# A change to a kernel

A Trainium2 kernel in raw Bass. Each change is traced through the code before it is run; then its result is given, and at the end why.

## The inputs

The reference program's inputs, by name, type and shape:

~~~text
L0_attn_x: float32 [4, 512, 128]
L0_attn_w_qkv: float32 [128, 384]
L0_attn_w_proj: float32 [128, 128]
L0_ffn_Wg: float32 [8, 128, 128]
L0_ffn_Wu: float32 [8, 128, 128]
L0_ffn_Wd: float32 [8, 128, 128]
L0_ffn_Wr: float32 [128, 8]
L0_ffn_temperature: float32 [1]
L1_attn_Wq: float32 [128, 128]
L1_attn_bq: float32 [128]
L1_attn_Wk: float32 [128, 128]
L1_attn_bk: float32 [128]
L1_attn_Wv: float32 [128, 128]
L1_attn_bv: float32 [128]
L1_attn_Wo: float32 [128, 128]
L1_attn_bo: float32 [128]
L1_ffn_router_w: float32 [32, 128]
L1_ffn_router_bias: float32 [32]
L1_ffn_gate_w: float32 [32, 128, 128]
L1_ffn_up_w: float32 [32, 128, 128]
L1_ffn_down_w: float32 [32, 128, 128]
L1_ffn_sgate_w: float32 [512, 128]
L1_ffn_sup_w: float32 [512, 128]
L1_ffn_sdown_w: float32 [128, 512]
~~~

## The kernel

This version passes the check below. Parts that the changes do not touch are left out, as marked.

~~~python
import math
from contextlib import ExitStack
import numpy as np
import concourse.bass as bass
from concourse import mybir
F32 = mybir.dt.float32
F32R = mybir.dt.float32r
U32 = mybir.dt.uint32
I32 = mybir.dt.int32
ALU = mybir.AluOpType
ACT = mybir.ActivationFunctionType
AX = mybir.AxisListType.X
P = 128
class Signal:
    def __init__(self, sem, step=1):
        self.sem, self.step, self.base = sem, step, 0
        self.inc = sem, step
    def __call__(self, n):
        return self.sem, self.base + n * self.step
    def ends(self, n):
        self.base += n * self.step
def build(nc, a, out):
    B, S, D = a["x"].shape
    T = B * S
    NT = T // P
    TB = S // P
    GW = 4 * P
    NG = T // GW
    PE, DVE, SCL, POOL, SP = nc.tensor, nc.vector, nc.scalar, nc.gpsimd, nc.sync
    with ExitStack() as ctx:
        def sb(name, shape, dt=F32, scope=ctx):
            return scope.enter_context(nc.sbuf_tensor(name, shape, dt))
        def signal(name, step=1):
            return Signal(ctx.enter_context(nc.semaphore(name)), step)
        banks = ctx.enter_context(nc.psum_tensor("banks", [P, 8, 512], F32))
        bank = [banks[:, n, :] for n in range(8)]
        x = sb("x", [P, NT, D])
        ROW = D + 12
# ... lines 39 to 41 left out
        ident = sb("ident", [P, P])
# ... lines 43 to 47 left out
        ones, before = sb("ones", [P, P]), sb("before", [P, P])
# ... lines 49 to 62 left out
        def load_x(g):
            SP.dma_start(x[:, 4 * g:4 * g + 4, :], xr[:, 4 * g:4 * g + 4, :]).then_inc(*x_loaded[g].inc)
# ... lines 65 to 82 left out
        def constants():
            POOL.memset(ident[:, :], 0.0).then_inc(*pool_const.inc)
# ... lines 85 to 136 left out
        def keep_busy(n, b):
            for _ in range(n):
                PE.matmul(b[:, 0:3 * D], ident[:, :], wqkv[:, :], start=True, stop=True)
        def keep_warm(n, b):
            for _ in range(n):
                PE.matmul(b[:, 0:P], ident[:, :], ident[:, :], start=True, stop=True)
        var_ready, rstd_ready, xn_ready = signal("var_ready"), signal("rstd_ready"), signal("xn_ready")
        xT_transposed, xT_ready = signal("xT_transposed"), signal("xT_ready")
        class Norm:
            def __init__(self, first, turn=None):
                self.first, self.turn = first, turn or range(first, first + NG)
# ... lines 148 to 161 left out
            def normalise(self, g):
                DVE.wait_ge(*rstd_ready(self.first + g + 1))
                if self.first:
                    DVE.wait_ge(*norms[self.first // NG - 1].transposed(g))
                for t in range(4 * g, 4 * g + 4):
                    last = DVE.tensor_scalar(xn[:, t, :], x[:, t, :], mv[:, t, 0:1], rstd[:, t:t + 1], ALU.subtract, ALU.mult)
                last.then_inc(*xn_ready.inc)
            def transposes(self, g):
                PE.wait_ge(*xn_ready(self.first + g + 1))
                if self.turn[g]:
                    PE.wait_ge(*xT_ready(self.turn[g]))
                for t in range(4):
                    last = PE.transpose(bank[6][:, t * P:(t + 1) * P], xn[:, 4 * g + t, :], ident[:, :])
                last.then_inc(*xT_transposed.inc)
            def copy(self, g):
                SCL.wait_ge(*self.transposed(g))
                SCL.copy(xnT[:, g * GW:(g + 1) * GW], bank[6][:, :]).then_inc(*xT_ready.inc)
# ... lines 179 to 182 left out
        norms = [Norm(NG * n) for n in range(4)] + [Norm(16, (16, 17, 19, 21)), Norm(20, (18, 20, 22, 23))]
        x_high, x_low = sb("x_high", [P, T], F32R), sb("x_low", [P, T], F32R)
        class Expert:
            def __init__(self, name, scope=ctx):
                self.w = sb(f"w{name}", [P, 3, P], F32, scope)
                self.high, self.low = (sb(f"w_{n}{name}", [P, 2, P], F32R, scope) for n in ("high", "low"))
        kept = [Expert(f"{n}") for n in range(4)]
        sg = [sb(f"sg{p}", [P, GW]) for p in range(2)]
        hT = [sb(f"hT{p}", [P, GW]) for p in range(2)]
# ... lines 192 to 196 left out
        gate_done, up_done, down_done = signal("gate_done"), signal("up_done"), signal("down_done")
        silu_done, hidden_done, added = signal("silu_done"), signal("hidden_done"), signal("added")
# ... lines 199 to 206 left out
        class FFN0:
            E = 8
            PARTS = ((0, 1), (1, 2), (2, NG))
# ... lines 210 to 228 left out
            def route(n):
                lo, hi = FFN0.PARTS[n]
                ids, N = slice(4 * lo, 4 * hi), 4 * (hi - lo)
# ... lines 232 to 274 left out
        NE, TOPK, SHARED = 32, 4, 4
        TILES = T * TOPK // P + NE - 1
        QUADS = (TILES + 3) // 4
        SLOT, GOAL_WEIGHT, WEIGHT = slice(D, D + TOPK), slice(D + TOPK, ROW), slice(D + 2 * TOPK, ROW)
        sorted_rows = nc.dram_tensor("sorted_rows", (NE * T, ROW), F32, kind="Internal").ap()
        expert_rows = nc.dram_tensor("expert_rows", (TOPK * T + 4 * QUADS * P, D), F32, kind="Internal").ap()
        zeroed = signal("zeroed", 16)
        def clear_sorted_rows():
            for c in range(NE * T // (16 * P)):
                SP.dma_start(sorted_rows[c * 16 * P:(c + 1) * 16 * P, :].rearrange("(p r) w -> p r w", r=16),
                             zeros[:, :].unsqueeze(1).broadcast_to([P, 16, ROW])).then_inc(*zeroed.inc)
        class Routed:
            loaded, down_loaded = [signal(f"routed_loaded{p}", 16) for p in range(2)], signal("routed_down_loaded", 16)
            high_ready, low_ready = signal("routed_high_ready"), signal("routed_low_ready")
            high, low = sb("routed_high", [P, NE, 2 * P], F32R), sb("routed_low", [P, NE, 2 * P], F32R)
            down = sb("routed_down", [P, NE, P])
        routed = Routed()
        def parts_of(home):
            flat, taken = home[:, :, :].rearrange("p e c -> p (e c)").bitcast(F32), [0]
            def part(*shape):
                start = taken[0]
                taken[0] += math.prod(shape)
                piece = flat[:, start:taken[0]]
                return piece if len(shape) == 1 else piece.rearrange("p (a b) -> p a b", b=shape[1])
            return part
        mask_ready, rank_mm, rows_ready, dispatched = signal("mask_ready"), signal("rank_mm"), signal("rows_ready"), signal("dispatched", 16)
        count_mm, tiles_ready, upto_mm, spread_ready, spread_mm, table_ready = (
            signal(n) for n in ("count_mm", "tiles_ready", "upto_mm", "spread_ready", "spread_mm", "table_ready"))
        tile_loaded, returned = ([signal(f"{n}{p}", 16) for p in range(m)] for n, m in (("tile_loaded", 3), ("returned", 6)))
        tT_mm, t_high_ready, t_low_ready, goal_ready = (signal(n) for n in ("tT_mm", "t_high_ready", "t_low_ready", "goal_ready"))
# ... lines 305 to 310 stand in the diff
        sp_register = [SP.alloc_register(f"sp_row{n}") for n in range(8)]
        z, hot, product, mask = (r[n] for n in "abcd")
        def product3(ps, expert, n, cols):
            PE.matmul(ps, expert.high[:, n, :], x_high[:, cols], start=True, stop=False)
            PE.matmul(ps, expert.high[:, n, :], x_low[:, cols], start=False, stop=False)
            return PE.matmul(ps, expert.low[:, n, :], x_high[:, cols], start=False, stop=True)
        class Sorted:
            def __init__(self, name, scope, norm, splits, steps, ins, outs, another):
                def own_sb(n, shape, dt=F32):
                    return sb(f"{n}_{name}", shape, dt, scope)
                self.own_sb, self.scope, self.norm, self.another = own_sb, scope, norm, another
                self.splits, self.first, self.steps, self.ins, self.outs = splits, steps, steps + 4 * SHARED, ins, outs
                self.expert_of, self.so_far = own_sb("expert_of", [P, NG, TOPK, 4]), own_sb("so_far", [P, NG + 1, NE])
                self.place, self.row_of = own_sb("place", [P, 4 * TOPK]), own_sb("row_of", [P, NG, 4 * TOPK], U32)
                self.column, self.tiles_of = own_sb("column", [32, 2]), own_sb("tiles_of", [32, 16])
                self.spread32 = product[0:32, :, :].rearrange("p t e -> p (t e)")[:, 0:2 * P].rearrange("p (c j) -> p c j", j=P)
                self.diagonal = hot[:, :, :].rearrange("p t e -> p (t e)")[:, 0:3 * P].rearrange("p (c j) -> p c j", j=P)
                self.chosen, self.opened = own_sb("chosen", [P, NE]), own_sb("opened", [P, NE])
                self.found, self.facts = own_sb("found", [P, 3, NE]), own_sb("facts", [P, 4])
                self.power, self.whole = own_sb("power", [P, 4, TOPK]), own_sb("whole", [P, 4, TOPK])
                self.table = own_sb("table", [1, 2, P], I32)
                self.expert_at, self.spare_at, self.valid = (own_sb(n, [P, P]) for n in ("expert_at", "spare_at", "valid"))
            VECTOR = ("variance", "normalised", "scores", "top", "hot", "counted", "weights", "rows")
            TABLES = ("count", "tiles", "table")
            SOON = dict(variance=0, normalised=1, transposes=2, copy=3, logits=3, split=4, scores=4, top=4, hot=5, counted=5,
                        exp=5, rank=5, weights=6, rows=6, low=7, count=7, tiles=8, table=9)
            SPREAD = dict(SOON, top=5, hot=6, counted=6, rank=6, weights=7, rows=7, low=9)
            def scalar_split(self, g):
                cols = slice(g * GW, (g + 1) * GW)
                SCL.wait_ge(*up_done(self.first // NG * (g + 1)))
                SCL.wait_ge(*self.norm.ready(g))
                SCL.copy(x_high[:, cols], xnT[:, cols]).then_inc(*x_high_ready.inc)
# ... lines 343 to 345 left out
            def pool_dispatch(self, g, power_after):
                POOL.wait_ge(*rows_ready(g + 1))
                for i in range(4 * TOPK):
                    if i == power_after and g < NG - 1:
                        self.norm.power(g + 1)
                    POOL.indirect_dma_start(sorted_rows, bass.IndirectOffsetOnAxis(self.row_of[:, g, i:i + 1], 0),
                                            rows_x[:, 4 * g + i % 4, :], None).then_inc(*dispatched.inc)
            def vector_group(self, g, updated):
                ts, ids = range(4 * g, 4 * g + 4), slice(4 * g, 4 * g + 4)
# ... lines 355 to 360 left out
                DV(DVE.tensor_tensor(zg, bank[7][:, 0:P].rearrange("p (t e) -> p t e", e=NE),
                                     rbias[:, :].unsqueeze(1).broadcast_to([P, 4, NE]), ALU.add))
# ... lines 363 to 365 left out
                DVE.tensor_tensor(power, top[:, ids, 0:TOPK], top[:, ids, 0:1].broadcast_to([P, 4, TOPK]), ALU.subtract).then_inc(*route_exp_in.inc)
# ... lines 367 to 375 left out
                DV(DVE.tensor_tensor(hot[:, :, :], iota_e[:, :].unsqueeze(1).broadcast_to([P, 4 * TOPK, NE]),
                                     experts.unsqueeze(2).broadcast_to([P, 4 * TOPK, NE]), ALU.is_equal))
# ... lines 378 to 406 left out
            def vector_low(self, g):
                cols = slice(g * GW, (g + 1) * GW)
                DVE.wait_ge(*x_high_ready(self.splits + g + 1))
                DVE.tensor_tensor(x_low[:, cols], xnT[:, cols], x_high[:, cols], ALU.subtract).then_inc(*sorted_low_ready.inc)
            def tensor_logits(self, g):
# ... lines 412 to 414 left out
                for t in range(4):
                    cols = slice((4 * g + t) * P, (4 * g + t + 1) * P)
                    last = PE.matmul(bank[7][:, t * NE:(t + 1) * NE], xnT[:, cols], Wr1[:, :], start=True, stop=True)
                last.then_inc(*logits_done.inc)
            def tensor_rank(self, g):
# ... lines 420 to 423 left out
                if g:
                    PE.wait_ge(*rows_ready(g))
                    PE.matmul(rank, ones[:, :], self.so_far[:, g, :].unsqueeze(1).broadcast_to([P, 4, NE]),
                              start=False, stop=False, skip_group_check=True)
                for t in range(3):
                    last = PE.matmul(rank[:, (t + 1) * NE:P], ones[:, :], mask[:, 4 * g + t, :].unsqueeze(1).broadcast_to([P, 3 - t, NE]),
                                     start=False, stop=t == 2, skip_group_check=True)
                last.then_inc(*rank_mm.inc)
            def vector_tables(self):
# ... lines 433 to 444 left out
                DV(DVE.tensor_tensor(chosen[:, :], opened[:, :], chosen[:, :], ALU.subtract))
                DVE.tensor_tensor(found[:, 0, :], iota_e[:, :], chosen[:, :], ALU.mult)
                DV(DVE.tensor_tensor(found[:, 1:3, :], bank[7][:, 32:96].rearrange("p (c e) -> p c e", e=NE),
                                     chosen[:, :].unsqueeze(1).broadcast_to([P, 2, NE]), ALU.mult))
                DV(DVE.tensor_reduce(out=facts[:, 0:3], in_=found[:, :, :], axis=AX, op=ALU.add))
                DV(DVE.tensor_scalar(facts[:, 3:4], own[:, :], facts[:, 1:2], float(P), ALU.subtract, ALU.mult))
                DVE.scalar_tensor_tensor(out=facts[:, 1:2], in0=facts[:, 0:1], scalar=float(T), in1=facts[:, 3:4], op0=ALU.mult, op1=ALU.add)
                DV(DVE.tensor_tensor(facts[:, 2:3], facts[:, 2:3], facts[:, 3:4], ALU.subtract))
                for n in range(3):
                    last = DVE.tensor_scalar(diagonal[:, n, :], ident[:, :], facts[:, n:n + 1], None, ALU.mult)
# ... lines 455 to 458 left out
                DVE.tensor_copy(self.table[0:1, :, :], spread[0:1, 0:2, :])
# ... lines 460 to 464 left out
            def tensor_tables(self):
                PE.wait_ge(*rows_ready(NG))
                PE.matmul(bank[7][0:32, 0:1], self.so_far[:, NG, :], ones[:, 0:1], start=True, stop=True).then_inc(*count_mm.inc)
# ... lines 468 to 470 left out
                PE.matmul(bank[7][:, 64:96], self.spread32[:, 0, :], ident[0:32, 0:32], start=True, stop=True).then_inc(*upto_mm.inc)
# ... lines 472 to 476 left out
            def scalar_shared(self, s):
                SCL.wait_ge(*gate_done(s + 1))
                if s > 1:
                    SCL.wait_ge(*hidden_done(s - 1))
                SCL.activation(sg[s % 2][:, :], bank[s % 2][:, :], ACT.Silu).then_inc(*silu_done.inc)
            def vector_shared(self, s):
                DVE.wait_ge(*silu_done(s + 1))
                DVE.wait_ge(*up_done(s + 1))
                if s > 1:
                    DVE.wait_ge(*down_done(s - 1))
                DVE.tensor_tensor(hT[s % 2][:, :], sg[s % 2][:, :], bank[2 + s % 2][:, :], ALU.mult).then_inc(*hidden_done.inc)
            def vector_shared_add(self, g):
                xg = x[:, 4 * g:4 * g + 4, :]
                DVE.wait_ge(*down_done(self.first + 4 * g + 4))
                DVE.scalar_tensor_tensor(out=xg, in0=bank[4 + g % 2][:, :].rearrange("p (j d) -> p j d", d=D), scalar=0.5,
                                         in1=xg, op0=ALU.mult, op1=ALU.add).then_inc(*shared_added.inc)
            def tensor_gate_up(self, s, experts, loads):
                g, e = divmod(s - self.first, SHARED)
                q, cols = s % 2, slice(g * GW, (g + 1) * GW)
# ... lines 496 to 501 left out
                product3(bank[q][:, :], experts[e], 0, cols).then_inc(*gate_done.inc)
                if s > 1:
                    PE.wait_ge(*hidden_done(s - 1))
                product3(bank[2 + q][:, :], experts[e], 1, cols).then_inc(*up_done.inc)
            def tensor_down(self, s, experts):
                g, e = divmod(s - self.first, SHARED)
                PE.wait_ge(*hidden_done(s + 1))
                if e == 0 and g > 1:
                    PE.wait_ge(*shared_added(g - 1))
                elif e == 0 and self.first:
                    PE.wait_ge(*scaled_done(self.first - 1 + g))
                for j in range(4):
                    last = PE.matmul(bank[4 + g % 2][:, j * P:(j + 1) * P], hT[s % 2][:, j * P:(j + 1) * P], experts[e].w[:, 2, :],
                                     start=e == j == 0, stop=e == j == SHARED - 1, skip_group_check=True)
                last.then_inc(*down_done.inc)
            def tiles(self):
                own_sb, table = self.own_sb, self.table
                tile = [own_sb(f"tile{p}", [P, 4, ROW]) for p in range(3)]
                goal = own_sb("goal", [P, 4 * QUADS], U32)
                match, both = own_sb("match", [P, 4, TOPK]), own_sb("both", [P, 4, 2, TOPK])
                part = [own_sb(f"part{p}", [P, 4, 2]) for p in range(3)]
                t_high, t_low = ([own_sb(f"t_{n}{p}", [P, GW], F32R) for p in range(2)] for n in ("high", "low"))
                h = [own_sb(f"h{p}", [P, GW]) for p in range(2)]
                y = [own_sb(f"y{p}", [P, GW]) for p in range(6)]
                back = [home.rearrange("p (t n d) -> p t n d", n=TOPK, d=D)
                        for home in (xnT[:, :], r_home[:, :, :, :].rearrange("p a t e -> p (a t e)"), x_high[:, :].bitcast(F32), x_low[:, :].bitcast(F32))]
                def tiles_of_quad(q):
                    return min(4, TILES - 4 * q)
# ... lines 530 to 535 stand in the diff
                    SP.wait_ge(*down_done(self.steps))
# ... lines 537 to 549 stand in the diff
                        SP.wait_ge(*returned[p](sum(tiles_of_quad(q) for q in range(p, QUADS, 6))))
                    for g in range(NG):
                        SP.dma_start(back[g].rearrange("p t n d -> p t (n d)"),
                                     expert_rows[g * TOPK * GW:(g + 1) * TOPK * GW, :].rearrange("(t p n) d -> p t (n d)", p=P, n=TOPK)
                                     ).then_inc(*back_loaded[g].inc)
# ... lines 555 to 686 stand in the diff
                scalar_engine()
                vector_engine()
                tensor_engine()
                self.pair = [home[:, :].rearrange("p (t d) -> p t d", d=D) for home in sg + hT]
                self.back, self.back_here = back, [s(1) for s in back_loaded]
                last_but_two = QUADS - 3
                self.all_but_last = returned[last_but_two % 6](4 * (last_but_two // 6 + 1))
                self.paired, self.combined = ([s(g + 1) for g in range(NG)] for s in (pair_added, combined))
                for s in (mask_ready, rank_mm, rows_ready, shared_added, combined, sorted_low_ready, pair_added):
                    s.ends(NG)
# ... lines 697 to 706 stand in the diff
                    s.ends(1)
            def pool_pair(self, g):
                POOL.wait_ge(*self.back_here[g])
                POOL.tensor_tensor(self.pair[g], self.back[g][:, :, 2, :], self.back[g][:, :, 3, :], ALU.add).then_inc(*pair_added.inc)
            def vector_combine(self, g):
                xg, b = x[:, 4 * g:4 * g + 4, :], self.back[g]
                DVE.wait_ge(*self.back_here[g])
                DV(DVE.tensor_tensor(xg, b[:, :, 0, :], xg, ALU.add))
                DV(DVE.tensor_tensor(xg, b[:, :, 1, :], xg, ALU.add))
                DVE.wait_ge(*self.paired[g])
                DVE.tensor_tensor(xg, self.pair[g], xg, ALU.add).then_inc(*combined.inc)
        def stage_ends(splits, steps, loads, ins, outs):
            for s in (x_high_ready, logits_done):
                s.ends(splits)
            for s in (gate_done, up_done, down_done, silu_done, hidden_done):
                s.ends(steps)
            for s in (w_high_ready, w_low_ready):
                s.ends(loads)
            for n in range(2):
                expert_loaded[n].ends(len(range(4 * n, min(loads, 4 * n + 4))))
            route_exp_in.ends(ins)
            route_exp_done.ends(outs)
        def load_experts(experts, source, n):
            for e, expert in enumerate(experts):
                SP.dma_start(expert.w[:, :, :], source[e:e + 1, :, :, :].rearrange("o p k n -> p (o k) n")).then_inc(*expert_loaded[n].inc)
        def high_part(expert, i):
            SCL.wait_ge(*expert_loaded[i // 4](4))
            SCL.copy(expert.high[:, :, :], expert.w[:, 0:2, :]).then_inc(*w_high_ready.inc)
        def low_part(expert, i):
            POOL.wait_ge(*w_high_ready(i + 1))
            POOL.tensor_tensor(expert.low[:, :, :], expert.w[:, 0:2, :], expert.high[:, :, :], ALU.subtract).then_inc(*w_low_ready.inc)
        def ffn0(updated, outer, norm, srt=None, following=None):
# ... lines 739 to 742 left out
            ys = [sb(f"ys{p}_{name}", [P, GW], F32, inner) for p in range(2)]
            fresh = experts[0:8] if first else experts[4:12]
            known = 0 if first else 4
            rows, STEPS = FFN0.E, NG * FFN0.E
            steps = STEPS + (4 * SHARED if srt else 0)
            fresh_loads = len(fresh)
            summed = [added(rows * (g + 1)) for g in range(NG)]
            POOL_ADDS = 12 if srt else STEPS
            def groups_at(s, piece):
                return [g for g in range(NG) if srt and s == rows * (g + 1) + (srt.SPREAD if g in (1, 2) else srt.SOON)[piece]]
            FOLLOWING = dict(statistics=1, normalised=4, transposes=5, copy=6)
            def following_at(s, piece):
                return [g for g in range(NG - 1) if following and s == rows * (g + 1) + FOLLOWING[piece]]
            def add(engine, s):
# ... lines 757 to 761 left out
                engine.tensor_tensor(xg, ys[s % 2][:, :].rearrange("p (j d) -> p j d", d=D), xg, ALU.add).then_inc(*added.inc)
            def sync_engine():
                if not first:
                    SP.wait_ge(*updated[-1])
# ... lines 766 to 770 left out
                if srt:
                    for c in range(8):
                        SP.dma_start(routed.down[:, 4 * c:4 * c + 4, :], a["ffn1_w"][4 + 4 * c:8 + 4 * c, :, 2, :]
                                     .rearrange("e k n -> k e n")).then_inc(*routed.down_loaded.inc)
            def pool_engine():
                def low(g):
                    cols = slice(g * GW, (g + 1) * GW)
                    POOL.wait_ge(*x_high_ready(g + 1))
                    POOL.tensor_tensor(x_low[:, cols], xnT[:, cols], x_high[:, cols], ALU.subtract).then_inc(*x_low_ready.inc)
# ... lines 780 to 790 left out
                for s in range(POOL_ADDS):
# ... lines 792 to 800 left out
                    for g in range(NG - 1):
                        if following and s == rows * (g + 1) + 1:
                            following.power(g)
                if srt:
                    POOL.wait_ge(*zeroed(NE))
                    for g, transfers in enumerate((6, 4, 3, 0)):
                        srt.pool_dispatch(g, transfers)
            def scalar_engine():
                if first:
                    SCL.activation(primed[:, :], off_center[:, :], ACT.Silu)
                norm.copy(0)
                SCL.wait_ge(*norm.ready(0))
                SCL.copy(x_high[:, 0:GW], xnT[:, 0:GW]).then_inc(*x_high_ready.inc)
# ... lines 814 to 817 left out
                norm.copy(1)
# ... lines 819 to 822 left out
                def scale(s):
# ... lines 824 to 826 left out
                    SCL.wait_ge(*down_done(s + 1))
                    if s > 1:
                        SCL.wait_ge(*added(s - 1))
                    for j in range(4):
                        t = 4 * g + j
                        last = SCL.mul(ys[s % 2][:, j * P:(j + 1) * P], bank[4 + s % 2][:, j * P:(j + 1) * P], wtab[:, t, e:e + 1])
                    last.then_inc(*scaled_done.inc)
                for s in range(steps):
                    if s < STEPS:
                        SCL.wait_ge(*gate_done(s + 1))
                        if s > 1:
                            SCL.wait_ge(*hidden_done(s - 1))
                        SCL.activation(sg[s % 2][:, :], bank[s % 2][:, :], ACT.Silu).then_inc(*silu_done.inc)
# ... lines 840 to 843 left out
                    if s in (4, 5):
                        norm.copy(s - 2)
                    for g in following_at(s, "copy"):
                        following.copy(g)
                    for g in groups_at(s, "copy"):
                        srt.norm.copy(g)
# ... lines 850 to 859 left out
            def vector_engine():
                def split(g):
                    cols = slice(g * GW, (g + 1) * GW)
                    DVE.wait_ge(*norm.ready(g))
                    DVE.tensor_copy(x_high[:, cols], xnT[:, cols]).then_inc(*x_high_ready.inc)
                def hidden(s):
                    DVE.wait_ge(*silu_done(s + 1))
                    DVE.wait_ge(*up_done(s + 1))
                    if s > 1:
                        DVE.wait_ge(*down_done(s - 1))
                    DVE.tensor_tensor(hT[s % 2][:, :], sg[s % 2][:, :], bank[2 + s % 2][:, :], ALU.mult).then_inc(*hidden_done.inc)
# ... lines 871 to 885 left out
                pieces = [srt.vector_group(g, summed) for g in range(NG)] if srt else []
# ... lines 887 to 921 left out
            def tensor_engine():
                def gate_up(s):
# ... lines 924 to 926 left out
                    q, cols = s % 2, slice(g * GW, (g + 1) * GW)
# ... lines 928 to 933 left out
                    product3(bank[q][:, :], experts[e], 0, cols).then_inc(*gate_done.inc)
                    if s > 1:
                        PE.wait_ge(*hidden_done(s - 1))
                    product3(bank[2 + q][:, :], experts[e], 1, cols).then_inc(*up_done.inc)
                def down(s):
                    if s >= STEPS:
                        return srt.tensor_down(s, experts[8:12])
                    PE.wait_ge(*hidden_done(s + 1))
# ... lines 942 to 946 left out
                    last.then_inc(*down_done.inc)
# ... lines 948 to 995 left out
        R = S // M
# ... lines 997 to 1000 left out
        def attn0(updated, scope, norm):
# ... lines 1002 to 1070 left out
            def pool_engine():
# ... lines 1072 to 1084 left out
                for c in range(8):
# ... lines 1086 to 1088 left out
                    POOL.wait_ge(*routed.loaded[c % 2](c // 2 + 1))
                    POOL.tensor_copy(routed.high[:, chunk, :], routed.low[:, chunk, :].bitcast(F32)).then_inc(*routed.high_ready.inc)
                    POOL.wait_ge(*routed.high_ready(c + 1))
                    POOL.tensor_tensor(routed.low[:, chunk, :], routed.low[:, chunk, :].bitcast(F32), routed.high[:, chunk, :],
                                       ALU.subtract).then_inc(*routed.low_ready.inc)
            def sync_engine():
                SP.wait_ge(*W_ready(B))
                SP.wait_ge(*KB_ready(B))
                for c in range(8):
                    if c > 1:
                        SP.wait_ge(*routed.high_ready(c - 1))
                    SP.dma_start(routed.low[:, 4 * c:4 * c + 4, :].bitcast(F32),
                                 a["ffn1_w"][4 + 4 * c:8 + 4 * c, :, 0:2, :].rearrange("e k c n -> k e (c n)")).then_inc(*routed.loaded[c % 2].inc)
            def scalar_engine():
                SCL.wait_ge(*updated[-1])
                SCL.wait_ge(*smalls)
                for b in range(B):
                    if b == 2:
                        norm.copy(NG - 1)
                    cols = slice(b * S, (b + 1) * S)
                    SCL.wait_ge(*q_mm(b + 1))
                    SCL.mul(qT[:, cols], bank[3 * (b % 2)][:, :], HD ** -0.5).then_inc(*q_ready.inc)
                    SCL.wait_ge(*v_mm(b + 1))
                    SCL.copy(v_sb[:, b * TB:(b + 1) * TB, :], bank[3 * (b % 2) + 2][:, :].rearrange("p (j d) -> p j d", d=D)).then_inc(*v_ready.inc)
# ... lines 1113 to 1119 left out
                def kernel2(n):
# ... lines 1121 to 1124 left out
                    elif step == 2 and b < B:
# ... lines 1126 to 1128 left out
                        SCL.copy(KT[:, :, :], pv(bank[6])).then_inc(*KT_ready.inc)
                def evict3(i):
                    if not by_dve(i):
# ... lines 1132 to 1134 left out
                        SCL.copy(E3T[i % 8], slot(i)[:, :]).then_inc(*t3_act.inc)
                def evict_yT(q):
                    SCL.wait_ge(*yT_mm(q + 1))
                    SCL.copy(yT[:, q, :], bank[4 + q % 2][:, 0:P]).then_inc(*yT_ready.inc)
# ... lines 1139 to 1149 left out
                for n in range(5):
# ... lines 1151 to 1154 left out
                    for b in range(B):
                        SCL.wait_ge(*Q_ready[b](n + 1))
                        SCL.mul(scaled[b][:, :, M:2 * M], Q[b][:, :, 0:M], -0.6875).then_inc(*scaled_ready[b].inc)
# ... lines 1158 to 1169 left out
                def evict_sv(t):
# ... lines 1171 to 1173 left out
                    SCL.copy(svT[t % 2][:, :], bank[6][:, 0:P]).then_inc(*svT_ready.inc)
# ... lines 1175 to 1181 left out
            def vector_engine():
# ... lines 1183 to 1188 left out
                def landmarks(b):
                    cols = slice(b * S, (b + 1) * S)
# ... lines 1191 to 1215 left out
                def kernel2(n):
# ... lines 1217 to 1224 left out
                    if step == 0:
                        DVE.wait_ge(*k2_mm(b + 1))
                        DV(DVE.tensor_reduce(out=m2[:, :], in_=pv(bank2), axis=AX, op=ALU.max))
                        DVE.tensor_tensor(kc[:, :, :], pv(bank2), m8(m2[:, :]), ALU.subtract).then_inc(*k2_sub.inc)
# ... lines 1229 to 1264 left out
                for n in range(6):
                    for b in range(B):
# ... lines 1267 to 1269 left out
                        combine(y_part[b][:, :, :], y[b], 13 / 2.75, product(b)[:, :, M:TC],
                                ALU.subtract).then_inc(*Q_ready[b].inc)
# ... lines 1272 to 1287 left out
                def softmax1(t):
                    for h in range(2):
# ... lines 1290 to 1294 left out
                        DVE.tensor_tensor(E1[t % 2][:, h * 512:(h + 1) * 512].rearrange("p (k m) -> p k m", m=M),
                                          pv(bank[i % 3]), m8(m1[h][:, :]), ALU.subtract).then_inc(*e1_in.inc)
# ... lines 1297 to 1305 left out
                def residual(t):
                    DVE.wait_ge(*pr_mm(t + 1))
                    DVE.tensor_tensor(x[:, t, :], bank[7][:, 0:D], x[:, t, :], ALU.add).then_inc(*res_done.inc)
# ... lines 1309 to 1315 left out
            def tensor_engine():
                PE.wait_ge(*smalls)
                for b in range(B):
                    cols = slice(b * S, (b + 1) * S)
# ... lines 1320 to 1329 left out
                    PE.matmul(bq[:, :], wqkv[:, 0:D], xnT[:, cols], start=True, stop=True).then_inc(*q_mm.inc)
                    PE.matmul(bk[:, :], wqkv[:, D:2 * D], xnT[:, cols], start=True, stop=True).then_inc(*k_mm.inc)
# ... lines 1332 to 1456 left out
                def transpose_sv(t):
# ... lines 1458 to 1460 left out
                    PE.transpose(bank[6][:, 0:P], sv[t % 2][:, :], ident[:, :]).then_inc(*svT_mm.inc)
                def output(t):
# ... lines 1463 to 1465 left out
                    PE.matmul(bank[7][:, 0:D], svT[t % 2][:, :], wproj[:, :], start=True, stop=True).then_inc(*pr_mm.inc)
# ... lines 1467 to 1487 left out
        def attn1(earlier, outer, norm, srt):
# ... lines 1489 to 1505 left out
            steps = 4 * SHARED
# ... lines 1507 to 1524 left out
            def scalar_engine():
# ... lines 1526 to 1531 left out
                def evict_v(b):
                    for h, n in ((0, 4), (1, NW - 4)):
                        SCL.wait_ge(*v_mm(2 * b + h + 1))
                        SCL.copy(vw[b % 2][:, 4 * h * D:(4 * h + n) * D], bank[2 + h][:, 0:n * P]).then_inc(*v_ready.inc)
# ... lines 1536 to 1544 left out
                def evict(b, h):
# ... lines 1546 to 1548 left out
                    SCL.copy(EwT[h][:, :, :].rearrange("p w q -> p (w q)"), bank[2 + h][:, 0:len(HALVES[h]) * P]).then_inc(*ewT_ready.inc)
# ... lines 1550 to 1557 left out
                SCL.wait_ge(*down_done(0))
# ... lines 1559 to 1593 left out
            def vector_engine():
# ... lines 1595 to 1608 left out
                def residual(b):
                    xs = x[:, b * TB:(b + 1) * TB, :]
                    DVE.wait_ge(*po_mm(b + 1))
                    DVE.tensor_tensor(xs, bank[6][:, :].rearrange("p (j d) -> p j d", d=D), xs, ALU.add).then_inc(*res_done.inc)
# ... lines 1613 to 1784 left out
        for g in range(NG):
            two.pool_pair(g)
            two.vector_combine(g)
            SP.wait_ge(*two.combined[g])
            SP.dma_start(o[:, 4 * g:4 * g + 4, :], x[:, 4 * g:4 * g + 4, :]).then_inc(*stored.inc)
        SP.wait_ge(*stored(NG))
# ... lines 1791 to 1821 left out
~~~

## The check

Each version is built for the chip and then run in the instruction-level simulator with its race detector on. The run must end, and the outputs must be finite and agree with the reference within bounds. A version can fail by a data race, a semaphore race, a deadlock, NaN or inf, wrong values, a read of memory that it has not written, or a refusal by the build. The simulator fills memory that was never written with NaN and refuses most reads of bytes that still belong to an earlier tile.

## Change 1, to the kernel above

~~~diff
--- before.py
+++ after.py
@@ -305,6 +305,7 @@
         pair_mm, silu_ready, hr_ready, hrT_mm, hrT_ready = (signal(n) for n in ("pair_mm", "silu_ready", "hr_ready", "hrT_mm", "hrT_ready"))
         rows_mm, rows_out_ready = signal("rows_mm"), signal("rows_out_ready")
         back_loaded = [signal(f"back_loaded{g}", 16) for g in range(NG)]
+        head_loaded = signal("head_loaded", 16)
         pair_added = signal("pair_added")
         shared_added, combined = signal("shared_added"), signal("combined")
         pe_register = [PE.alloc_register(f"pe_expert{n}") for n in range(8)]
@@ -530,6 +531,20 @@
                 def pairs(q):
                     b = 2 + 2 * (q % 2)
                     return banks[:, b:b + 2, :].rearrange("p b (i c) -> p (b i) c", c=2 * P)
+                halves = [slice(0, 2), slice(2, 4)]
+                half_cols = [slice(0, 2 * P), slice(2 * P, GW)]
+                def quad(signal_of_quad, q):
+                    return signal_of_quad(q + 2)
+                def left(signal_of_quad, q, half=1):
+                    return signal_of_quad(2 * q + half + 1 if q < 2 else q + 3)
+                def loaded(q):
+                    return tile_loaded[q % 3](4 * (q // 3) + (4 if q % 3 else 2))
+                def bank_of_rows(q, i):
+                    return bank[i // 2 if q == 0 else q % 2][:, i * P:(i + 1) * P]
+                def bank_of_hT(q, i):
+                    return bank[4 if q == 0 and i > 1 else 6][:, i * P:(i + 1) * P]
+                def bank_of_y(q, i):
+                    return bank[0 if q < 2 and i > 1 else 7][:, i * P:(i + 1) * P]
                 def sync_engine():
                     SP.wait_ge(*table_ready(1))
                     SP.load(sp_register, table[0:1, 1, 0:8])
@@ -537,13 +552,14 @@
                     SP.wait_ge(*dispatched(4 * TOPK * NG))
                     for q in range(QUADS):
                         if q > 2:
-                            SP.wait_ge(*tT_mm(q - 2))
+                            SP.wait_ge(*quad(tT_mm, q - 3))
                             SP.wait_ge(*goal_ready(q - 2))
                         if q > 0 and q % 2 == 0:
                             SP.load(sp_register, table[0:1, 1, 4 * q:4 * q + 8])
                         for i in range(4):
                             row = SP.snap(sp_register[4 * (q % 2) + i], min_val=0, max_val=NE * T - P)
-                            SP.dma_start(tile[q % 3][:, i, :], sorted_rows[bass.ds(row, P), :]).then_inc(*tile_loaded[q % 3].inc)
+                            SP.dma_start(tile[q % 3][:, i, :], sorted_rows[bass.ds(row, P), :]).then_inc(
+                                *(head_loaded if q == 0 and i > 1 else tile_loaded[q % 3]).inc)
                         if q == 3 and self.another:
                             load_experts(kept, a["ffn1_w"][0:4, :, :, :], 0)
                     for p in range(6):
@@ -555,132 +571,201 @@
                 def pool_engine():
                     for q in range(QUADS):
                         POOL.wait_ge(*goal_ready(q + 1))
-                        POOL.wait_ge(*rows_out_ready(q + 1))
+                        POOL.wait_ge(*left(rows_out_ready, q, 0 if q < 2 else 1))
                         for i in range(tiles_of_quad(q)):
+                            if q < 2 and i == 2:
+                                POOL.wait_ge(*left(rows_out_ready, q))
                             POOL.indirect_dma_start(expert_rows, bass.IndirectOffsetOnAxis(goal[:, 4 * q + i:4 * q + i + 1], 0),
                                                     y[q % 6][:, i * P:(i + 1) * P], None).then_inc(*returned[q % 6].inc)
                 def scalar_engine():
+                    def high_half(n):
+                        SCL.wait_ge(*tT_mm(n + 1))
+                        SCL.copy(t_high[0][:, half_cols[n]], bank[n][:, half_cols[n]]).then_inc(*t_high_ready.inc)
+                    def silu_half(n):
+                        SCL.wait_ge(*pair_mm(n + 1))
+                        if n == 0:
+                            SCL.wait_ge(*hidden_done(self.steps))
+                        SCL.activation(sg[0][:, half_cols[n]].rearrange("p (i n) -> p i n", n=P), pairs(0)[:, halves[n], 0:P],
+                                       ACT.Silu).then_inc(*silu_ready.inc)
+                    def evict_hT_half(n):
+                        SCL.wait_ge(*hrT_mm(n + 1))
+                        if n == 0:
+                            SCL.wait_ge(*down_done(self.steps))
+                        SCL.copy(hT[0][:, half_cols[n]], bank[(6, 4)[n]][:, half_cols[n]]).then_inc(*hrT_ready.inc)
+                    def weighted_y_half(q, n):
+                        SCL.wait_ge(*goal_ready(q + 1))
+                        SCL.wait_ge(*left(rows_mm, q, n))
+                        for i in range(2 * n, 2 * n + 2):
+                            last = SCL.mul(y[q][:, i * P:(i + 1) * P], bank_of_y(q, i), part[q][:, i, 1:2])
+                        last.then_inc(*rows_out_ready.inc)
                     def high(q):
-                        SCL.wait_ge(*tT_mm(q + 1))
+                        SCL.wait_ge(*quad(tT_mm, q))
                         if q > 1:
-                            SCL.wait_ge(*pair_mm(q - 1))
+                            SCL.wait_ge(*quad(pair_mm, q - 2))
                         SCL.copy(t_high[q % 2][:, :], bank[q % 2][:, :]).then_inc(*t_high_ready.inc)
                     def silu(q):
-                        SCL.wait_ge(*pair_mm(q + 1))
-                        SCL.wait_ge(*hidden_done(self.steps))
+                        SCL.wait_ge(*quad(pair_mm, q))
                         if q > 1:
-                            SCL.wait_ge(*hr_ready(q - 1))
+                            SCL.wait_ge(*quad(hr_ready, q - 2))
                         SCL.activation(sg[q % 2][:, :].rearrange("p (i n) -> p i n", n=P), pairs(q)[:, :, 0:P], ACT.Silu).then_inc(*silu_ready.inc)
                     def evict_hT(q):
-                        SCL.wait_ge(*hrT_mm(q + 1))
-                        SCL.wait_ge(*down_done(self.steps))
+                        SCL.wait_ge(*quad(hrT_mm, q))
                         if q > 1:
-                            SCL.wait_ge(*rows_mm(q - 1))
+                            SCL.wait_ge(*left(rows_mm, q - 2))
                         SCL.copy(hT[q % 2][:, :], bank[6][:, :]).then_inc(*hrT_ready.inc)
                     def weighted_y(q):
                         SCL.wait_ge(*goal_ready(q + 1))
-                        SCL.wait_ge(*rows_mm(q + 1))
+                        SCL.wait_ge(*left(rows_mm, q))
                         if q > 5:
                             SCL.wait_ge(*returned[q % 6](4 * (q // 6)))
                         for i in range(4):
-                            cols = slice(i * P, (i + 1) * P)
-                            last = SCL.mul(y[q % 6][:, cols], bank[7][:, cols], part[q % 3][:, i, 1:2])
+                            last = SCL.mul(y[q % 6][:, i * P:(i + 1) * P], bank_of_y(q, i), part[q % 3][:, i, 1:2])
                         last.then_inc(*rows_out_ready.inc)
-                    high(0)
-                    for n in range(QUADS):
+                    high_half(0)
+                    high_half(1)
+                    silu_half(0)
+                    silu_half(1)
+                    evict_hT_half(0)
+                    high(1)
+                    evict_hT_half(1)
+                    weighted_y_half(0, 0)
+                    weighted_y_half(0, 1)
+                    silu(1)
+                    high(2)
+                    evict_hT(1)
+                    weighted_y_half(1, 0)
+                    weighted_y_half(1, 1)
+                    for n in range(2, QUADS):
                         silu(n)
                         if n + 1 < QUADS:
                             high(n + 1)
-                        if n > 1:
+                        if n > 2:
                             weighted_y(n - 1)
                         evict_hT(n)
-                        if n == 0:
-                            weighted_y(0)
                     weighted_y(QUADS - 1)
                 def vector_engine():
+                    def low_half(n):
+                        DVE.wait_ge(*t_high_ready(n + 1))
+                        DVE.tensor_tensor(t_low[0][:, half_cols[n]], bank[n][:, half_cols[n]], t_high[0][:, half_cols[n]],
+                                          ALU.subtract).then_inc(*t_low_ready.inc)
                     def low_t(q):
-                        DVE.wait_ge(*t_high_ready(q + 1))
+                        DVE.wait_ge(*quad(t_high_ready, q))
                         if q > 1:
-                            DVE.wait_ge(*pair_mm(q - 1))
+                            DVE.wait_ge(*quad(pair_mm, q - 2))
                         DVE.tensor_tensor(t_low[q % 2][:, :], bank[q % 2][:, :], t_high[q % 2][:, :], ALU.subtract).then_inc(*t_low_ready.inc)
                     def goals(q):
                         rows, js = tile[q % 3], slice(4 * q, 4 * q + 4)
-                        DVE.wait_ge(*tile_loaded[q % 3](4 * (q // 3) + 4))
+                        DVE.wait_ge(*loaded(q))
+                        if q == 0:
+                            DVE.wait_ge(*head_loaded(2))
                         DV(DVE.tensor_tensor(match[:, :, :], rows[:, :, SLOT], self.expert_at[:, js].unsqueeze(2).broadcast_to([P, 4, TOPK]), ALU.is_equal))
                         DV(DVE.tensor_tensor(both[:, :, :, :], rows[:, :, GOAL_WEIGHT].rearrange("p i (c n) -> p i c n", n=TOPK),
                                              match[:, :, :].unsqueeze(2).broadcast_to([P, 4, 2, TOPK]), ALU.mult))
                         if q > 2:
-                            DVE.wait_ge(*rows_out_ready(q - 2))
+                            DVE.wait_ge(*left(rows_out_ready, q - 3))
                         DV(DVE.tensor_reduce(out=part[q % 3][:, :, :], in_=both[:, :, :, :], axis=AX, op=ALU.add))
                         DVE.tensor_tensor(goal[:, js], part[q % 3][:, :, 0], self.spare_at[:, js], ALU.add).then_inc(*goal_ready.inc)
-                    def hidden(q):
-                        DVE.wait_ge(*silu_ready(q + 1))
+                    def hidden(q, those=slice(0, 4)):
                         if q > 1:
-                            DVE.wait_ge(*hrT_mm(q - 1))
-                        DVE.tensor_tensor(h[q % 2][:, :].rearrange("p (i n) -> p i n", n=P), sg[q % 2][:, :].rearrange("p (i n) -> p i n", n=P),
-                                          pairs(q)[:, :, P:2 * P], ALU.mult).then_inc(*hr_ready.inc)
-                    low_t(0)
+                            DVE.wait_ge(*quad(hrT_mm, q - 2))
+                        cols = slice(P * those.start, P * those.stop)
+                        DVE.tensor_tensor(h[q % 2][:, cols].rearrange("p (i n) -> p i n", n=P), sg[q % 2][:, cols].rearrange("p (i n) -> p i n", n=P),
+                                          pairs(q)[:, those, P:2 * P], ALU.mult).then_inc(*hr_ready.inc)
+                    low_half(0)
+                    low_half(1)
                     goals(0)
-                    for n in range(QUADS):
-                        hidden(n)
-                        if n + 1 < QUADS:
-                            low_t(n + 1)
-                            goals(n + 1)
+                    for n in range(2):
+                        DVE.wait_ge(*silu_ready(n + 1))
+                        hidden(0, halves[n])
+                    for q in range(1, QUADS):
+                        low_t(q)
+                        goals(q)
+                        DVE.wait_ge(*quad(silu_ready, q))
+                        hidden(q)
                 def tensor_engine():
                     PE.wait_ge(*table_ready(1))
-                    PE.wait_ge(*shared_added(NG))
                     PE.wait_ge(*routed.low_ready(8))
                     PE.wait_ge(*routed.down_loaded(8))
-                    keep_busy(8, bank[5])
-                    def transposes(q):
-                        PE.wait_ge(*tile_loaded[q % 3](4 * (q // 3) + 4))
-                        if q > 1:
-                            PE.wait_ge(*t_low_ready(q - 1))
-                        for i in range(4):
-                            last = PE.transpose(bank[q % 2][:, i * P:(i + 1) * P], tile[q % 3][:, i, 0:D], ident[:, :])
+                    def transposes(q, those=range(4)):
+                        for i in those:
+                            last = PE.transpose(bank_of_rows(q, i), tile[q % 3][:, i, 0:D], ident[:, :])
                         last.then_inc(*tT_mm.inc)
                     expert = {}
-                    def gate_up_rows(q):
-                        if q % 2 == 0:
-                            PE.load(pe_register, table[0:1, 0, 4 * q:4 * q + 8])
-                            for i in range(8):
-                                expert[4 * q + i] = PE.snap(pe_register[i], min_val=0, max_val=NE - 1)
-                        PE.wait_ge(*t_low_ready(q + 1))
-                        if q > 1:
-                            PE.wait_ge(*hr_ready(q - 1))
-                        for i in range(4):
+                    def experts_of(q):
+                        PE.load(pe_register, table[0:1, 0, 4 * q:4 * q + 8])
+                        for i in range(8):
+                            expert[4 * q + i] = PE.snap(pe_register[i], min_val=0, max_val=NE - 1)
+                    def gate_up_rows(q, those=range(4)):
+                        for i in those:
                             ps, rows = pairs(q)[:, i, :], slice(i * P, (i + 1) * P)
                             w = bass.ds(expert[4 * q + i], 1)
                             PE.matmul(ps, t_high[q % 2][:, rows], routed.high[:, w, :].rearrange("p o c -> p (o c)"), start=True, stop=False)
                             PE.matmul(ps, t_high[q % 2][:, rows], routed.low[:, w, :].rearrange("p o c -> p (o c)"), start=False, stop=False)
                             last = PE.matmul(ps, t_low[q % 2][:, rows], routed.high[:, w, :].rearrange("p o c -> p (o c)"), start=False, stop=True)
                         last.then_inc(*pair_mm.inc)
-                    def transposes_h(q):
-                        PE.wait_ge(*hr_ready(q + 1))
-                        if q > 0:
-                            PE.wait_ge(*hrT_ready(q))
-                        for i in range(4):
-                            last = PE.transpose(bank[6][:, i * P:(i + 1) * P], h[q % 2][:, i * P:(i + 1) * P], ident[:, :])
+                    def transposes_h(q, those=range(4)):
+                        for i in those:
+                            last = PE.transpose(bank_of_hT(q, i), h[q % 2][:, i * P:(i + 1) * P], ident[:, :])
                         last.then_inc(*hrT_mm.inc)
-                    def down_rows(q):
-                        PE.wait_ge(*hrT_ready(q + 1))
-                        if q > 0:
-                            PE.wait_ge(*rows_out_ready(q))
-                        for i in range(4):
+                    def down_rows(q, those=range(4)):
+                        for i in those:
                             w = bass.ds(expert[4 * q + i], 1)
-                            last = PE.matmul(bank[7][:, i * P:(i + 1) * P], hT[q % 2][:, i * P:(i + 1) * P],
+                            last = PE.matmul(bank_of_y(q, i), hT[q % 2][:, i * P:(i + 1) * P],
                                              routed.down[:, w, :].rearrange("p o c -> p (o c)"), start=True, stop=True)
                         last.then_inc(*rows_mm.inc)
-                    transposes(0)
-                    for n in range(QUADS):
+                    experts_of(0)
+                    keep_busy(4, bank[0])
+                    PE.wait_ge(*loaded(0))
+                    transposes(0, range(2))
+                    PE.wait_ge(*head_loaded(2))
+                    transposes(0, range(2, 4))
+                    PE.wait_ge(*t_low_ready(1))
+                    gate_up_rows(0, range(2))
+                    PE.wait_ge(*t_low_ready(2))
+                    gate_up_rows(0, range(2, 4))
+                    PE.wait_ge(*shared_added(NG))
+                    PE.wait_ge(*hr_ready(1))
+                    transposes_h(0, range(2))
+                    PE.wait_ge(*loaded(1))
+                    transposes(1)
+                    PE.wait_ge(*hr_ready(2))
+                    transposes_h(0, range(2, 4))
+                    PE.wait_ge(*hrT_ready(1))
+                    down_rows(0, range(2))
+                    PE.wait_ge(*hrT_ready(2))
+                    down_rows(0, range(2, 4))
+                    PE.wait_ge(*quad(t_low_ready, 1))
+                    gate_up_rows(1)
+                    PE.wait_ge(*loaded(2))
+                    PE.wait_ge(*left(rows_out_ready, 0))
+                    transposes(2)
+                    PE.wait_ge(*quad(hr_ready, 1))
+                    transposes_h(1)
+                    PE.wait_ge(*quad(hrT_ready, 1))
+                    down_rows(1, range(2))
+                    PE.wait_ge(*quad(t_low_ready, 2))
+                    down_rows(1, range(2, 4))
+                    for n in range(2, QUADS):
+                        if n % 2 == 0:
+                            experts_of(n)
+                        PE.wait_ge(*quad(t_low_ready, n))
+                        PE.wait_ge(*quad(hr_ready, n - 2))
                         gate_up_rows(n)
                         if n + 1 < QUADS:
+                            PE.wait_ge(*loaded(n + 1))
+                            PE.wait_ge(*quad(t_low_ready, n - 1))
+                            if n == 3:
+                                PE.wait_ge(*left(rows_out_ready, 1))
                             transposes(n + 1)
-                        if n > 1:
+                        if n > 2:
+                            PE.wait_ge(*quad(hrT_ready, n - 1))
+                            PE.wait_ge(*left(rows_out_ready, n - 2))
                             down_rows(n - 1)
+                        PE.wait_ge(*quad(hr_ready, n))
+                        PE.wait_ge(*quad(hrT_ready, n - 1))
                         transposes_h(n)
-                        if n == 0:
-                            down_rows(0)
+                    PE.wait_ge(*quad(hrT_ready, QUADS - 1))
+                    PE.wait_ge(*left(rows_out_ready, QUADS - 2))
                     down_rows(QUADS - 1)
                 sync_engine()
                 pool_engine()
@@ -697,10 +782,14 @@
                 for s in (count_mm, tiles_ready, upto_mm, spread_ready, spread_mm, table_ready):
                     s.ends(1)
                 dispatched.ends(4 * TOPK * NG)
-                for s in (tT_mm, t_high_ready, t_low_ready, goal_ready, pair_mm, silu_ready, hr_ready, hrT_mm, hrT_ready, rows_mm, rows_out_ready):
-                    s.ends(QUADS)
+                goal_ready.ends(QUADS)
+                for s in (tT_mm, t_high_ready, t_low_ready, pair_mm, silu_ready, hr_ready, hrT_mm, hrT_ready):
+                    s.ends(QUADS + 1)
+                for s in (rows_mm, rows_out_ready):
+                    s.ends(QUADS + 2)
                 for p in range(3):
-                    tile_loaded[p].ends(4 * len(range(p, QUADS, 3)))
+                    tile_loaded[p].ends(4 * len(range(p, QUADS, 3)) - (0 if p else 2))
+                head_loaded.ends(2)
                 for p in range(6):
                     returned[p].ends(sum(tiles_of_quad(q) for q in range(p, QUADS, 6)))
                 for s in back_loaded:
~~~

### Trace

1. Hunks in order.
 - Signals: adds `head_loaded`, step 16.
 - Helpers: `quad` gives q+2, `left` gives split counts, `loaded` counts tile DMAs, and three functions choose banks.
 - SP: tiles 2 and 3 of quad 0 increment `head_loaded`; the reload wait becomes `quad(tT_mm, q - 3)`.
 - POOL: waits per half for q<2.
 - SCL: half versions of high, silu, evict and weighted_y, and a new opening order.
 - DVE: `low_half`, a split `hidden(0)`, and the silu wait moved out of `hidden`.
 - PE: waits moved out of the helpers, an opening written out by hand, `keep_busy(4, bank[0])`, and a later `shared_added(NG)` wait.
 - Ends: QUADS+1, QUADS+2, `tile_loaded[0]` less 2, and `head_loaded` 2.

2. Sizes. NG=4, T=2048 and D=128 follow from the norm indices and the `[P, 4, P]` views. TILES = 64+31 = 95 and QUADS = 24. `tiles_of_quad(23)` = 3, as before.

3. Do the counts agree? `tT_mm` rises to 1 and 2 in quad 0, 3 in quad 1, and q+2 after; `quad` gives 2, 3, 4. The last is 25 = QUADS+1. `t_high_ready`, `t_low_ready`, `pair_mm`, `silu_ready`, `hr_ready`, `hrT_mm` and `hrT_ready` each have two halves for quad 0 only, so they match too. `rows_mm` and `rows_out_ready` go 1,2 | 3,4 | 5 and on. `left(q)` gives 2, 4, then q+3 = 5 for q=2, and 26 = QUADS+2 for q=23. `goal_ready` is not split and ends at 24.

4. Tile loads. `tile_loaded[0]` receives 2 increments for q=0 and 4 for each of 7 later quads, 30 in all; `ends` gives 4*8-2 = 30. `loaded(3)` = 6 and `loaded(1)` = 4. Can a load of quad 3 help satisfy the wait for 2? It is issued only after `tT_mm` 2 and `goal_ready` 1. These come after both waits on `loaded(0)` and both waits on `head_loaded(2)`. No mixed increments, and both waits are for the full count, as the Trainium skill's DMA page requires.

5. The moved `shared_added(NG)` wait. `keep_busy(4, bank[0])`, T0a (bank 0), T0b (bank 1), and G0a/G0b (banks 2 and 3) now run before it. Who last read those banks? Shared silu reads 0/1 and `vector_shared` reads 2/3. PE's `tensor_down` waits `hidden_done(s + 1)`, and hidden waits for silu; the PE call order of the last shared step is left out, but the old PE wait for `shared_added(NG)` needs every down ahead of it in that in-order stream. Banks 0–3 are therefore free. Banks 4/5 are still read by `vector_shared_add`; their first new writers are H0b (bank 4) and G1 (4, 5), both after the `shared_added(NG)` wait. Bank 7 is released by `table_ready(1)`; bank 6 is first written by H0a, after the same wait as formerly.

6. Quad 0 data. T0a writes bank 0 columns 0:256, which `high_half(0)` and `low_half(0)` read; T0b writes bank 1 columns 256:512, with the same columns in half 1. G0a writes `pairs(0)` items 0,1, which are bank 2; G0b writes bank 3. Silu and hidden read one bank per half, after `pair_mm` 1 or 2. While PE writes bank 3, SCL may read bank 2: these are different banks, so no collision. T1 takes all of bank 1 after `t_low_ready(2)`, when both readers are finished. H0a is in bank 6 and H0b in bank 4; `(6, 4)[n]` reads them with the right columns.

7. Down outputs. D0a writes bank 7, D0b writes bank 0 columns 256:512. Is bank 0 free? `t_low_ready(1)` was observed, and low follows high, so yes. Could D0b meet the read of bank 7 by `weighted_y_half(0, 0)`? No, it is in bank 0. T2 overwrites bank 0 after `left(rows_out_ready, 0)` = 2. D1a reuses bank 7 after that same wait. D1b writes bank 0 again: T2's readers are high(2) and low_t(2), and `quad(t_low_ready, 2)` = 4 stands directly before it. T4 writes bank 0 at n=3, after `left(rows_out_ready, 1)` = 4. D2 writes bank 7 after the same 4.

8. G1 writes banks 4/5 where H0b had bank 4. The reader `evict_hT_half(1)` gives `hrT_ready` 2, waited before D0b. H1 in bank 6 follows `hrT_ready(1)`. G2 waits `hr_ready` 2 for banks 2/3; G3 waits 3 for 4/5. T3 in bank 1 waits `t_low_ready` 3; H2 waits `hrT_ready` 3.

9. SBUF reuse. high(2) rewrites `t_high[0]` after `pair_mm` 2, and those products followed both lows. low_t(2) waits for `pair_mm` 2. silu(2) waits `hr_ready` 2, hidden(2) waits `hrT_mm` 2, evict(2) waits `rows_mm` 2 and evict(3) waits 4. `sg[0]` is entered after `hidden_done(self.steps)` and `hT[0]` after `down_done(self.steps)`; SCL's stream keeps those waits for the later `sg[1]` and `hT[1]`. goals(3) rewrites `part[0]` after `rows_out_ready` 2; goals(4) waits for 4.

10. Does the opening deadlock? SCL: high0a, high0b, silu0a, silu0b, evict0a, high1, evict0b, y0a, y0b, silu1, high2, evict1, y1a, y1b. PE: T0a, T0b, G0a, G0b, H0a, T1, H0b, D0a, D0b, G1, T2, H1, D1a, D1b. high1 needs T1, which precedes H0b. T2 needs y0b, which needs only D0b and goals(0). silu1 needs G1, high2 needs T2, evict1 needs H1, which needs hidden(1) after silu1. D1b needs low_t(2), behind hidden(1) and high2. All can advance. DVE's goals(1) needs its load alone.

11. Steady trips. n=2: G2, T3, then H2 needs silu(2) and hidden(2); SCL then runs high(3) on T3 and evict(2). n=3: T4 needs y1b, earlier on SCL; D2 needs evict(2); y(2) follows D2; H3 needs hidden(3); evict(3) follows. n=23: there is no T24, then D22, H23, and D23 after `hrT_ready` 25 and `rows_out_ready` 25. SCL finishes with y(23) on `rows_mm` 26.

12. POOL scatters items 0,1 after count 1 (or 3) and items 2,3 after 2 (or 4); each `y` half is written in full. `returned` totals are the same.

13. Registers. `experts_of(0)` covers quads 0 and 1, `experts_of(2)` quads 2 and 3. Values are snapped, so D3 after `experts_of(4)` keeps its own, the same order as earlier. Shapes such as `pairs(q)[:, those, P:2 * P]` are `[P, 2, P]` on both sides. The PSUM operands go to SCL and DVE only, with one PSUM input per DVE instruction.

14. Left open: the total number of semaphores with one more is not printed, nor is any use of the split counters in omitted lines. The printed loop values agree. The riskiest new access is D1b into bank 0 over T2's rows, closed by `PE.wait_ge(*quad(t_low_ready, 2))`; its reuse by T4 is closed by the `n == 3` wait. The forecast is a pass.

Verdict before the run: it passes the check (chance of passing: 88 in 100).

### Result

The version passed the check. It also gave the right result on a Trainium2 chip.

## Why change 1 passed

A near version failed with a data race:

~~~text
PsumBankConflict: PSUM bank conflict (core 0): Activation READ(banks) and the earlier PE WRITE(banks) both use PSUM bank 7, partitions 0-31, and nothing orders them: the earlier instruction is PE instruction #2651 and engine Activation is only synchronized with PE instructions through #2649.
Prior Instruction I-9243 :  PE Matmult out=[dt.float32@banks_set+3968:[[4096, 128], [1, 128]]] in=[dt.float32@routed_down_set:R[PE_tmp_9241][[4096, 128], [1, 128]], dt.float32@hT1_set+384:[[512, 128], [1, 128]]] start_tensor_calc=True stop_tensor_calc=True tile_size=(128, 128) tile_position=(0, 0)  update:S[rows_mm]++1
[cut]
~~~

From that version to this one:

~~~diff
--- before.py
+++ after.py
@@ -545,5 +545,5 @@
                     return bank[4 if q == 0 and i > 1 else 6][:, i * P:(i + 1) * P]
                 def bank_of_y(q, i):
-                    return bank[0 if q == 0 and i > 1 else 7][:, i * P:(i + 1) * P]
+                    return bank[0 if q < 2 and i > 1 else 7][:, i * P:(i + 1) * P]
                 def sync_engine():
                     SP.wait_ge(*table_ready(1))
@@ -744,4 +744,5 @@
                     PE.wait_ge(*quad(hrT_ready, 1))
                     down_rows(1, range(2))
+                    PE.wait_ge(*quad(t_low_ready, 2))
                     down_rows(1, range(2, 4))
                     for n in range(2, QUADS):
@@ -754,4 +755,6 @@
                             PE.wait_ge(*loaded(n + 1))
                             PE.wait_ge(*quad(t_low_ready, n - 1))
+                            if n == 3:
+                                PE.wait_ge(*left(rows_out_ready, 1))
                             transposes(n + 1)
                         if n > 2:
~~~

The easiest place to break is the second half of quad 1's down products. On SCL, `weighted_y_half(1, 0)` starts after `rows_mm` 3, while PE may already be issuing `down_rows(1, range(2, 4))`. The near version sent those products to bank 7, the bank that half 0 reads. Its message names an Activation read and PE #2651 in bank 7. The write starts at 3968 = 7*512 + 384, so i = 3, and it takes `hT1` from 384. The wait reached only #2649, likely the last product of `down_rows(1, range(2))`. Different columns do not help: by the Trainium skill's PSUM page, two engines on one bank and quadrant at once collide.

Here `bank_of_y` has `q < 2`, so items 2 and 3 of quad 1 go to bank 0. That bank then holds the rows of `transposes(2)`, read by `high(2)` and `low_t(2)`. `PE.wait_ge(*quad(t_low_ready, 2))`, value 4, stands before the products, and `low_t(2)` itself follows `high(2)`. Later `transposes(4)` overwrites bank 0. Under `n == 3`, `PE.wait_ge(*left(rows_out_ready, 1))`, also 4, orders it after `weighted_y_half(1, 1)`. Moving the bank without either of these two waits was not run.

The trace in hindsight. The forecast was right. Step 7 decided it: it separates the two halves of the down outputs by bank, and closes the reuse of bank 0 with `t_low_ready` 4 and `rows_out_ready` 4. It asks the collision question for quad 0's halves only; for quad 1 it gives the banks and waits without stating the bank 7 clash that the near version shows. Step 5 rested partly on left-out lines (the PE call order of the last shared step), and step 14 left the semaphore total and omitted uses of the split counters open; the passing run settles these for the checker, and the separate chip run gave the right result.

To carry over. When a PSUM result is split so that one half is evacuated while the other is still being computed, check that the halves lie in different banks, and then that each borrowed bank's earlier readers and next writer are ordered by a wait.
